# A change to a kernel

A Trainium2 kernel in Tile. Each change is traced through the code before it is run; then its result is given, and at the end why.

## The reference

~~~python
import numpy as np
import jax
import jax.numpy as jnp
def _softmax(x, axis=-1):
    return jax.nn.softmax(x, axis=axis)
def _gelu(x):
    return jax.nn.gelu(x, approximate=True)
def _silu(x):
    return jax.nn.silu(x)
def _sigmoid(x):
    return jax.nn.sigmoid(x)
def _layernorm(x, axis=-1, eps=1e-5):
    m = jnp.mean(x, axis=axis, keepdims=True)
    v = jnp.var(x, axis=axis, keepdims=True)
    return (x - m) / jnp.sqrt(v + eps)
def _scatter_add(tgt, idx, src, axis=0):
    return tgt.at[idx].add(src)
def _segment_sum(src, seg, n):
    return jax.ops.segment_sum(src, seg, n)
kernel_name = 'mk_adj_preln_d1_adj_256_ff77d3'
def setup_inputs(seed: int = 0):
    np.random.seed(seed)
    _w = jnp.asarray
    def _rec_inputs():
        import jax
        import jax.numpy as jnp
        _gk = jax.random.key(seed)
        x = 7.22e-05 + 1 * jax.random.normal(jax.random.fold_in(_gk, 1), (64, 256, 256), jnp.float32)
        _a = jax.random.bernoulli(jax.random.fold_in(_gk, 2), 0.0625, (64, 256, 256))
        _a = jnp.logical_or(_a, jnp.swapaxes(_a, -1, -2))
        _a = jnp.logical_or(_a, jnp.eye(256, dtype=bool))
        _af = _a.astype(jnp.float32)
        adj = _af
        return x, adj
    x, adj = _rec_inputs()
    def _L0_gnn_setup():
        import jax, jax.numpy as jnp
        import numpy as np
        from jax import lax
        DIM = 256
        EPS = 1e-05
        def _bn(h, g, b, m, v):
            scale = g / jnp.sqrt(v + EPS)
            return h * scale[None, :, None] + (b - m * scale)[None, :, None]
        def _conv1d(h, w, pad):
            return lax.conv_general_dilated(h, w, window_strides=(1,), padding=[(pad, pad)], dimension_numbers=('NCH', 'OIH', 'NCH'))
        key = jax.random.key(seed)
        ks = jax.random.split(key, 16)
        bs, n, d = (16, 2048, DIM)
        s = 0.05
        return {'x': jax.random.normal(ks[0], (bs, n, d), jnp.float32), 'mask': jnp.ones((bs, n, n), jnp.float32), 'w_se': jax.random.normal(ks[1], (3, d), jnp.float32) * s, 'b_se': jnp.zeros((3,), jnp.float32), 'conv1_w': jax.random.normal(ks[2], (d, d, 1), jnp.float32) * s, 'bn1_g': jnp.ones((d,), jnp.float32), 'bn1_b': jnp.zeros((d,), jnp.float32), 'bn1_m': jnp.zeros((d,), jnp.float32), 'bn1_v': jnp.ones((d,), jnp.float32), 'conv2_w': jax.random.normal(ks[3], (d, d, 17), jnp.float32) * s, 'bn2_g': jnp.ones((d,), jnp.float32), 'bn2_b': jnp.zeros((d,), jnp.float32), 'bn2_m': jnp.zeros((d,), jnp.float32), 'bn2_v': jnp.ones((d,), jnp.float32), 'w_msg': jax.random.normal(ks[4], (d, d), jnp.float32) * s, 'b_msg': jnp.zeros((d,), jnp.float32), 'w_ih': jax.random.normal(ks[5], (3 * d, 2 * d), jnp.float32) * s, 'b_ih': jnp.zeros((3 * d,), jnp.float32), 'w_hh': jax.random.normal(ks[6], (3 * d, d), jnp.float32) * s, 'b_hh': jnp.zeros((3 * d,), jnp.float32)}
    _L0_gnn_all = _L0_gnn_setup()
    _L0_gnn_in = {k: v for k, v in _L0_gnn_all.items() if k in ('w_se', 'b_se', 'conv1_w', 'bn1_g', 'bn1_b', 'bn1_m', 'bn1_v', 'conv2_w', 'bn2_g', 'bn2_b', 'bn2_m', 'bn2_v', 'w_msg', 'b_msg', 'w_ih', 'b_ih', 'w_hh', 'b_hh', )}
    del _L0_gnn_all
    return {
        "x": x,
        "adj": adj,
        "L0_gnn_w_se": _L0_gnn_in["w_se"],
        "L0_gnn_b_se": _L0_gnn_in["b_se"],
        "L0_gnn_conv1_w": _L0_gnn_in["conv1_w"],
        "L0_gnn_bn1_g": _L0_gnn_in["bn1_g"],
        "L0_gnn_bn1_b": _L0_gnn_in["bn1_b"],
        "L0_gnn_bn1_m": _L0_gnn_in["bn1_m"],
        "L0_gnn_bn1_v": _L0_gnn_in["bn1_v"],
        "L0_gnn_conv2_w": _L0_gnn_in["conv2_w"],
        "L0_gnn_bn2_g": _L0_gnn_in["bn2_g"],
        "L0_gnn_bn2_b": _L0_gnn_in["bn2_b"],
        "L0_gnn_bn2_m": _L0_gnn_in["bn2_m"],
        "L0_gnn_bn2_v": _L0_gnn_in["bn2_v"],
        "L0_gnn_w_msg": _L0_gnn_in["w_msg"],
        "L0_gnn_b_msg": _L0_gnn_in["b_msg"],
        "L0_gnn_w_ih": _L0_gnn_in["w_ih"],
        "L0_gnn_b_ih": _L0_gnn_in["b_ih"],
        "L0_gnn_w_hh": _L0_gnn_in["w_hh"],
        "L0_gnn_b_hh": _L0_gnn_in["b_hh"],
    }
def reference(x, adj, L0_gnn_w_se, L0_gnn_b_se, L0_gnn_conv1_w, L0_gnn_bn1_g, L0_gnn_bn1_b, L0_gnn_bn1_m, L0_gnn_bn1_v, L0_gnn_conv2_w, L0_gnn_bn2_g, L0_gnn_bn2_b, L0_gnn_bn2_m, L0_gnn_bn2_v, L0_gnn_w_msg, L0_gnn_b_msg, L0_gnn_w_ih, L0_gnn_b_ih, L0_gnn_w_hh, L0_gnn_b_hh):
    import jax
    import jax.numpy as jnp
    def _L0_gnn_ref(x, mask, w_se, b_se, conv1_w, bn1_g, bn1_b, bn1_m, bn1_v, conv2_w, bn2_g, bn2_b, bn2_m, bn2_v, w_msg, b_msg, w_ih, b_ih, w_hh, b_hh):
        import jax, jax.numpy as jnp
        import numpy as np
        from jax import lax
        DIM = 256
        EPS = 1e-05
        def _bn(h, g, b, m, v):
            scale = g / jnp.sqrt(v + EPS)
            return h * scale[None, :, None] + (b - m * scale)[None, :, None]
        def _conv1d(h, w, pad):
            return lax.conv_general_dilated(h, w, window_strides=(1,), padding=[(pad, pad)], dimension_numbers=('NCH', 'OIH', 'NCH'))
        d = x.shape[-1]
        xc = jnp.transpose(x, (0, 2, 1))
        h = _bn(_conv1d(xc, conv1_w, 0), bn1_g, bn1_b, bn1_m, bn1_v)
        h = jax.nn.relu(h)
        h = _bn(_conv1d(h, conv2_w, 8), bn2_g, bn2_b, bn2_m, bn2_v)
        x_conv = jnp.transpose(jax.nn.relu(h + xc), (0, 2, 1))
        s = x @ w_se.T + b_se
        sq = jnp.sum(s * s, axis=-1)
        dist = sq[:, :, None] + sq[:, None, :] - 2.0 * jnp.einsum('bnd,bmd->bnm', s, s)
        A = jnp.exp(-dist) * mask
        msg = jax.nn.relu(x @ w_msg.T + b_msg)
        x_nmp = jnp.einsum('bnm,bmd->bnd', A, msg)
        x_in = jnp.concatenate([x_conv, x_nmp], axis=-1)
        gi = x_in @ w_ih.T + b_ih
        gh = x @ w_hh.T + b_hh
        gi_r, gi_z, gi_n = (gi[..., :d], gi[..., d:2 * d], gi[..., 2 * d:])
        gh_r, gh_z, gh_n = (gh[..., :d], gh[..., d:2 * d], gh[..., 2 * d:])
        r = jax.nn.sigmoid(gi_r + gh_r)
        z = jax.nn.sigmoid(gi_z + gh_z)
        nn_ = jnp.tanh(gi_n + r * gh_n)
        return (1.0 - z) * nn_ + z * x
    h = jnp.maximum(_layernorm(x, axis=-1), 0.0)
    x = x + _L0_gnn_ref(h, adj, L0_gnn_w_se, L0_gnn_b_se, L0_gnn_conv1_w, L0_gnn_bn1_g, L0_gnn_bn1_b, L0_gnn_bn1_m, L0_gnn_bn1_v, L0_gnn_conv2_w, L0_gnn_bn2_g, L0_gnn_bn2_b, L0_gnn_bn2_m, L0_gnn_bn2_v, L0_gnn_w_msg, L0_gnn_b_msg, L0_gnn_w_ih, L0_gnn_b_ih, L0_gnn_w_hh, L0_gnn_b_hh)
    return x
~~~

## The kernel

This version passes the check below. Parts that the changes do not touch are left out, as marked.

~~~python
from collections import deque
from contextlib import ExitStack
import cmath
import math
import numpy as np
import concourse.bass as bass
import concourse.tile as tile
from concourse import mybir
from concourse.masks import make_identity
from concourse._compat import with_exitstack
FP = mybir.dt.float32
U16 = mybir.dt.uint16
AF = mybir.ActivationFunctionType
ALU = mybir.AluOpType
LN_EPS = 1e-5
BN_EPS = 1e-5
R2 = math.sqrt(0.5)
C8, T8 = math.cos(math.pi / 8), math.tan(math.pi / 8)
C16, T16 = math.cos(math.pi / 16), math.tan(math.pi / 16)
C5, T5 = math.cos(5 * math.pi / 16), math.tan(5 * math.pi / 16)
class Slots:
    def __init__(self, t, A, n, E):
        self.t = t.rearrange("p (a c n e) -> p a c n e", a=A, c=2, n=n)
    def among(self, a, b):
        s = Slots.__new__(Slots)
        s.t = self.t[:, a:b]
        return s
    def __call__(self, c, s, n=1, step=1):
        if c is None:
            v = self.t.rearrange("p a c n e -> p (a c) n e")
        else:
            v = self.t[:, :, c]
        return v[:, :, s:s + step * (n - 1) + 1:step, :]
class Fft:
    def __init__(self, vector, scalar):
        self.v, self.a = vector, scalar
    def stt(self, out, x, s, y):
        self.v.scalar_tensor_tensor(out, x, s, y, op0=ALU.mult, op1=ALU.add)
    def add(self, out, x, y):
        self.v.tensor_add(out, x, y)
    def sub(self, out, x, y):
        self.v.tensor_sub(out, x, y)
    def scale(self, x, s):
        self.a.mul(x, x, s)
    def odd(self, V, T, S):
        q = [self.sub(T(None, 0, 2), V(None, 6, 2), V(None, 2, 2)),
             self.add(T(None, 2, 2), V(None, 6, 2), V(None, 2, 2)),
             self.stt(V(None, 6, 2), T(None, 0, 2), -R2, V(None, 4, 2)),
             self.stt(V(None, 2, 2), T(None, 2, 2), -R2, V(None, 0, 2)),
             self.stt(V(None, 4, 2), T(None, 0, 2), R2, V(None, 4, 2)),
             self.stt(V(None, 0, 2), T(None, 2, 2), R2, V(None, 0, 2))]
        for h in (0, 2):
            q += [self.stt(T(None, h), V(None, h + 1), -T8, V(None, h + 5)),
                  self.stt(T(None, h + 1), V(None, h + 5), T8, V(None, h + 1))]
        for h in (0, 2):
            re, im, s = (T(None, h), T(None, h + 1), 1) if h == 0 else (T(None, h + 1), T(None, h), -1)
            q += [self.stt(V(None, h + 5), re, -s * C8, V(None, h + 4)),
                  self.stt(V(None, h + 1), im, -C8, V(None, h)),
                  self.stt(V(None, h + 4), re, s * C8, V(None, h + 4)),
                  self.stt(V(None, h), im, C8, V(None, h))]
        for h, t in ((0, T16), (2, T5)):
            q += [self.stt(T(0, h, 2), V(1, h, 2), -t, V(1, h + 4, 2)),
                  self.stt(T(1, h, 2), V(1, h + 4, 2), t, V(1, h, 2))]
        for h in range(4):
            c = C16 if h < 2 else C5
            re, im, s = (T(0, h), T(1, h), 1) if h % 2 == 0 else (T(1, h), T(0, h), -1)
            q += [self.stt(V(1, h + 4), re, -s * c, V(0, h + 4)),
                  self.stt(V(1, h), im, -c, V(0, h)),
                  self.stt(V(0, h + 4), re, s * c, V(0, h + 4)),
                  self.stt(V(0, h), im, c, V(0, h))]
        return q + [self.add(S(None, 0, 4), V(None, 4, 4), V(None, 0, 4))]
    def even(self, U, PT, T):
        return [self.add(PT(None, 0, 4), U(None, 4, 4), U(None, 0, 4)),
                self.sub(U(None, 0, 4), U(None, 4, 4), U(None, 0, 4)),
                self.add(T(None, 0, 2), PT(None, 0, 2), PT(None, 2, 2)),
                self.sub(PT(None, 2, 2), PT(None, 0, 2), PT(None, 2, 2)),
                self.sub(T(None, 2), U(None, 1), U(None, 3)),
                self.add(T(None, 3), U(None, 1), U(None, 3)),
                self.add(PT(None, 0), T(None, 0), T(None, 1)),
                self.sub(PT(None, 1), T(None, 0), T(None, 1)),
                self.stt(U(None, 1), T(None, 2), -R2, U(None, 0)),
                self.stt(U(None, 3), T(None, 3), -R2, U(None, 2)),
                self.stt(U(None, 0), T(None, 2), R2, U(None, 0)),
                self.stt(U(None, 2), T(None, 3), R2, U(None, 2)),
                self.sub(T(0, 0), PT(1, 2), PT(1, 3)),
                self.add(T(0, 1), PT(1, 2), PT(1, 3)),
                self.stt(T(1, 0, 2), U(1, 2, 2), -T8, U(1, 0, 2)),
                self.stt(T(1, 2, 2), U(1, 0, 2), T8, U(1, 2, 2)),
                self.stt(PT(1, 2), T(0, 0), -R2, PT(0, 2)),
                self.stt(PT(1, 3), T(0, 1), -R2, PT(0, 3)),
                self.stt(PT(0, 2), T(0, 0), R2, PT(0, 2)),
                self.stt(PT(0, 3), T(0, 1), R2, PT(0, 3)),
                self.stt(U(1, 0), T(1, 0), -C8, U(0, 0)),
                self.stt(U(1, 2), T(1, 2), -C8, U(0, 2)),
                self.stt(U(1, 1), T(1, 3), C8, U(0, 1)),
                self.stt(U(1, 3), T(1, 1), -C8, U(0, 3)),
                self.stt(U(0, 0), T(1, 0), C8, U(0, 0)),
                self.stt(U(0, 2), T(1, 2), C8, U(0, 2)),
                self.stt(U(0, 1), T(1, 3), -C8, U(0, 1)),
                self.stt(U(0, 3), T(1, 1), C8, U(0, 3)),
                self.add(U(1, 7), PT(0, 0), PT(1, 0)),
                self.sub(PT(1, 0), PT(0, 0), PT(1, 0)),
                self.add(U(None, 6), PT(None, 2), PT(None, 3)),
                self.add(U(0, 7), PT(0, 1), PT(1, 1)),
                self.add(U(None, 4, 2), U(None, 0, 2), U(None, 2, 2))]
    def branch_back(self, Y, T, h):
        t = T5 if h else T16
        b = h // 2
        d = (lambda c, s, n=1: T(c, s, n))
        q = [self.sub(d(0, 0, 2), Y(0, h, 2), Y(1, h, 2)),
             self.sub(d(0, 2, 2), Y(0, h + 4, 2), Y(1, h + 4, 2)),
             self.add(Y(0, h, 2), Y(0, h, 2), Y(1, h, 2)),
             self.add(Y(0, h + 4, 2), Y(0, h + 4, 2), Y(1, h + 4, 2)),
             self.stt(Y(1, h, 2), d(0, 2, 2), t, d(0, 0, 2)),
             self.stt(Y(1, h + 4, 2), d(0, 0, 2), -t, d(0, 2, 2))]
        q += [self.sub(T(0, 0, 2), Y(0, h, 2, 4), Y(0, h + 1, 2, 4)),
              self.sub(T(1, 0), Y(1, h), Y(1, h + 5)),
              self.add(T(1, 1), Y(1, h + 4), Y(1, h + 1)),
              self.add(Y(0, h, 2, 4), Y(0, h, 2, 4), Y(0, h + 1, 2, 4)),
              self.add(Y(1, h), Y(1, h), Y(1, h + 5)),
              self.sub(Y(1, h + 4), Y(1, h + 4), Y(1, h + 1)),
              self.stt(Y(None, h + 1), T(None, 1), T8, T(None, 0)),
              self.stt(Y(None, h + 5), T(None, 0), -T8, T(None, 1))]
        return q
    def odd_back(self, Y, T):
        q = []
        for c, ro in ((0, 1.0), (1, C5 / C16)):
            q += [self.stt(T(c, 0), Y(c, 2), -ro, Y(c, 0)),
                  self.stt(T(c, 2), Y(c, 6), -ro, Y(c, 4)),
                  self.stt(T(c, 1), Y(c, 7), -ro, Y(c, 1)),
                  self.stt(T(c, 3), Y(c, 3), ro, Y(c, 5)),
                  self.stt(Y(c, 0), Y(c, 2), ro, Y(c, 0)),
                  self.stt(Y(c, 4), Y(c, 6), ro, Y(c, 4)),
                  self.stt(Y(c, 1), Y(c, 7), ro, Y(c, 1)),
                  self.stt(Y(c, 5), Y(c, 3), -ro, Y(c, 5))]
        q += [self.add(Y(None, 2, 2), T(None, 0, 2), T(None, 2, 2)),
              self.sub(Y(None, 6, 2), T(None, 2, 2), T(None, 0, 2))]
        return q
    def odd_factors(self, Y):
        return [self.scale(Y(c, s, 2, 4), f) for c, s, f in (
            (0, 1, C8), (1, 0, C16), (1, 1, C16 * C8), (0, 2, R2), (0, 3, R2 * C8), (1, 2, R2 * C16),
            (1, 3, R2 * C16 * C8))]
# ... lines 143 to 156 left out
    def q_factors(self, Y):
        return [self.scale(Y(c, s, 2, 2), f) for c, s, f in ((0, 1, R2), (1, 0, C8), (1, 1, R2 * C8))]
    def p_back(self, Y, T):
        return [self.sub(T(0, 0), Y(1, 4), Y(0, 4)),
# ... lines 161 to 171 left out
                self.sub(Y(0, 6, 2), T(0, 0, 2), Y(0, 6, 2))]
    def join(self, Yu, Yv, T, part):
        yu, yv, t = (lambda s, v=v: v(None, s, 4).rearrange("p (o g) n e -> p o g (n e)", o=2)[:, :, part]
                     for v in (Yu, Yv, T))
        return [self.add(t(0), yu(4), yu(0)),
                self.sub(yu(4), yu(4), yu(0)),
                self.sub(yv(0), t(0), yv(0)),
                self.sub(yv(4), yu(4), yv(4))]
WIDTH = {FP: 4, U16: 2}
class Task:
    __slots__ = ("engine", "call", "cost", "size", "preds", "succs", "late", "first", "begin", "done")
    def __init__(self, engine, call, cost, size, first):
        self.engine, self.call, self.cost, self.size, self.first = engine, call, cost, size, first
        self.preds, self.succs, self.late = set(), [], math.inf
class Proxy:
    def __init__(self, rec, name):
        self.rec, self.name = rec, name
    def __getattr__(self, op):
        return lambda *args, **kw: self.rec.record(self.name, op, args, kw)
class Recorder:
    LANES = 8
    TURN = 1.9
    CALM = 20.0
    LAG = {"tensor": 0.25, "vector": 0.14, "scalar": 0.16, "gpsimd": 0.2, "sync": 0.0}
    OWN = {"tensor": 0.0, "vector": 0.12, "scalar": 0.12, "gpsimd": 0.1, "sync": 0.0}
    def __init__(self, nc):
        self.nc, self.tasks, self.live, self.masks = nc, [], {}, {}
        self.first, self.planned, self.dma = None, 0, 2.3
        self.lanes = [deque([0.0] * self.LANES) for _ in range(2)]
        self.free = dict.fromkeys(self.LAG, 0.0)
        self.last, self.behind = {}, None
        for name in ("tensor", "vector", "scalar", "gpsimd", "sync"):
            setattr(self, name, Proxy(self, name))
# ... lines 205 to 233 left out
    def run(self, ap):
        n = WIDTH[ap.dtype]
        for step, count in reversed(list(ap.ap)):
            if step * WIDTH[ap.dtype] != n and count > 1:
                break
            n *= count
        return n
    def share(self, *aps):
        dims = [next((n for _, n in ap.ap if n > 1), 1) for ap in aps]
        return max(k for k in range(1, 17) if all(n % k == 0 for n in dims))
# ... lines 244 to 246 left out
        m, keep = self.mask(ap), []
# ... lines 248 to 264 left out
        size = 0
# ... lines 266 to 304 left out
    def lag(self, u, v):
        return 0.0 if u.size else (self.OWN if u.engine == v.engine else self.LAG)[u.engine]
    def cost(self, t):
        return 3.2 + t.size if t.size else t.cost
    def plan(self, fixed=False):
# ... lines 310 to 327 left out
        def enable(k):
            at = max((T[p].done + self.lag(T[p], T[k]) for p in T[k].preds), default=0.0)
            ready[T[k].engine].append((at, k))
# ... lines 331 to 336 left out
        def when(e, at, t):
            now = max(free[e], at)
            if t.size:
                now = max(now, self.lanes[e == "gpsimd"][0])
                if e != "gpsimd" and self.pace + self.CALM < t.late < math.inf:
                    now = max(now, self.dma - 1.0)
            return now
# ... lines 344 to 377 left out
        return order
    def emit(self, fixed=False):
        for k in self.plan(fixed):
            self.tasks[k].call()
ROOTS = [cmath.exp(1j * math.pi * (f + 8 * h + 16 * c) / 16) for f in (1, 5) for c in (0, 1) for h in (0, 1)]
ROOTS += [cmath.exp(1j * math.pi * (f + 8 * c) / 8) for c in (0, 1) for f in (1, 5)]
ROOTS += [cmath.exp(1j * math.pi * (1 + 4 * c) / 4) for c in (0, 1)] + [1j]
def filter_points(bins, taps):
    cols = []
    for n in bins:
        z = [(ROOTS[n] if n < 15 else 1.0) ** (taps - 1 - t) for t in range(taps)]
        if n < 15:
            cols += [[v.real for v in z], [v.imag - v.real for v in z], [-v.real - v.imag for v in z]]
        else:
            cols += [[1.0] * taps, [(-1.0) ** (taps - 1 - t) for t in range(taps)]]
    return np.array(cols, np.float64).T
# ... lines 394 to 412 left out
):
    nc = Recorder(tc.nc)
    P = 128
    B, N, D = x.shape
    G = 2
    GB = 8
    PB = GB // G
    NB = B // GB
    NP = B // G
    DC = D // P
    MC = N // P
    W = G * N
    TAPS = c2_wT.shape[1]
    SE = se_wT.shape[1]
    KD = 3 * SE
    Q = 32
    L = 16
    NW = N // L
    BINS = 16
    assert DC == 2 and MC == 2 and W == 512 and B % GB == 0 and KD <= Q
    assert TAPS == L + 1 and NW == 16
    const = ctx.enter_context(tc.tile_pool(name="const", bufs=1))
    psum = ctx.enter_context(tc.tile_pool(name="psum", bufs=1, space=bass.MemoryType.PSUM))
    dram = ctx.enter_context(tc.tile_pool(name="dram", bufs=1, space=bass.MemoryType.DRAM))
    ctx.enter_context(tc.nc.allow_non_contiguous_dma(reason="vectors with channels on partitions"))
    ctx.enter_context(tc.manual_schedule())
    class Ring:
        def __init__(self, tiles):
            self.tiles, self.n = list(tiles), -1
        def __call__(self):
            self.n += 1
            return self.tiles[self.n % len(self.tiles)]
    def keep(name, *dims):
        return const.tile([P, *dims], FP, name=name)
    SL = GB * DC * L * NW
    Ut, Vt = (keep(n, SL) for n in ("U", "V"))
    PTt, Svt, Tt = (keep(n, SL // 2) for n in ("PT", "Sv", "T"))
    fft = Fft(nc.vector, nc.scalar)
    ident = keep("ident", P)
    make_identity(tc.nc, ident)
    neg_half = keep("neg_half", G * MC)
    nc.gpsimd.memset(neg_half, -0.5)
    w_ih = keep("w_ih", 2 * DC, 3 * D)
    w_hh = keep("w_hh", DC, 3 * D)
    w_c1 = keep("w_c1", DC, D)
    w_msg = keep("w_msg", DC, D + SE)
    b_msg = keep("b_msg", D + SE)
    Z = keep("z", 2, G * MC, Q)
    ZT = keep("zT", (1 + MC) * P)
    h1 = keep("h1", G * DC, L, NW + 2)
    x_rows, adj_rows = keep("x", G * MC, D), keep("adj", G * MC, N)
    e_tile, msg_tile = keep("e", G, MC, N), keep("msg", G, MC, D + SE)
    hts = Ring(keep(f"hT{k}", DC, W) for k in range(6))
    st, mv, rstd, shift = (Ring(keep(f"{name}{k}", *dims) for k in range(2)) for name, dims in (
        ("st", (G * MC, 6)), ("mv", (G * MC, 2)), ("rstd", (G * MC,)), ("shift", (G * MC,))))
    SLOTS = 9
    WARM = 24
    slots = [keep(f"wb{k}", DC, D) for k in range(SLOTS)]
    aux = Ring(psum.tile([P, W], FP, name=f"aux{k}") for k in range(4))
    acc = Ring(psum.tile([P, 2, W], FP, name=f"acc{k}") for k in range(2))
    stage_ctx = ExitStack()
    stage = stage_ctx.enter_context(tc.tile_pool(name="stage", bufs=1))
    adjh = keep("adjh", 2 * MC * W // 2).bitcast(U16).rearrange("p (k w) -> p k w", w=W)
    IN = ("h", "xc", "xn")
    U, V = (Slots(t, GB * DC, L // 2, NW) for t in (Ut, Vt))
    PT, Sv, T = (Slots(t, GB * DC, L // 4, NW) for t in (PTt, Svt, Tt))
    Yu = V
    def rows(t, g):
        return t[g].rearrange("(b h c) d -> h b (c d)", h=L // 2, c=MC)
    def row_tile(t, g):
        return t[:, g * MC:(g + 1) * MC, :].rearrange("p c d -> p (c d)")
    def graph(t, g):
        return t[:, g * N:(g + 1) * N]
    def chunk(t, g, c):
        return t[:, g * N + c * P:g * N + (c + 1) * P]
    SPARE = {k + 1: t[:, SL // 4:] for k, t in enumerate((Tt, Svt, PTt))}
    X, ADJ, HT, XNM, STATS = {}, {}, {}, {}, {}
    def load_rows(t, src, i, eng, rows=rows):
        for g in range(G):
            eng.dma_start(out=row_tile(t, g), in_=rows(src, G * i + g))
    def blocks(t, g):
        return t[g].rearrange("(b h c) d -> b h (c d)", h=L // 2, c=MC)
    def load_x(i, eng=nc.sync):
        if i >= NP:
            return
        X[i] = SPARE[i].rearrange("p (q d) -> p q d", d=D) if i in SPARE else x_rows
        load_rows(X[i], x, i, eng, blocks if i <= PB else rows)
    BY_DMA = 4
    ADJD = {}
    def turn_adj(i):
        if i >= NP:
            return
        nc.sync.dma_start_transpose(out=halves, in_=adj[G * i:G * (i + 1)].rearrange("g n m -> (g n) m").bitcast(U16))
        ADJD[i] = halves_d()
        nc.sync.dma_start(out=ADJD[i].rearrange("k p n -> p k n"), in_=halves)
    def load_adj(i, eng=nc.gpsimd):
        if i >= NP:
            return
        if i < BY_DMA:
            load_rows(adj_rows, adj, i, eng)
            return
        for q in range(2 * MC):
            v = ADJD[i].rearrange("k (a h q) n -> q h (k a) n", a=2 * MC, h=L // 2)
            nc.sync.dma_start(out=adjh[:, q], in_=v[q])
    def join_adj(i):
        if not BY_DMA <= i < NP:
            return
        v = adj_rows.bitcast(U16).rearrange("p (g c) (n j) -> p j c g n", g=G, j=2)
        u = adjh.rearrange("p (c j) (g n) -> p j c g n", j=2, g=G)
        for j in range(2):
            nc.scalar.copy(v[:, j], u[:, j])
    halves_d = Ring(dram.tile([2 * MC, P, W], U16, name=f"halves_d{k}") for k in range(6))
    KG = P // TAPS
    NG = -(-P // KG)
    FULL = NG - 1
    MAIN = KG * TAPS // 16 * 16
    PARTS = [(0, FULL // 6), (FULL // 6, FULL // 3), (FULL // 3, FULL)]
    PASSES = [range(0, 6), range(6, 12), range(12, 16)]
    taps = stage.tile([KG * TAPS, NG, DC, D], FP, name="taps")
    evicted = Ring(stage.tile([P, W], FP, name=f"fo{k}") for k in range(8))
    bank_points = [filter_points(p, TAPS) for p in PASSES]
    points = [stage.tile([P, KG * f.shape[1]], FP, name=f"points{n}") for n, f in enumerate(bank_points)]
    def load_taps(dc, a, b, eng):
        v = c2_wT[dc * P + a * KG:dc * P + b * KG].rearrange("(g k) t o -> (k t) g o", k=KG)
        eng.dma_start(out=taps[:MAIN, a:b, dc, :], in_=v[:MAIN])
    def load_last_taps(dc, eng):
        v = c2_wT[dc * P:dc * P + FULL * KG].rearrange("(g k) t o -> (k t) g o", k=KG)
        eng.dma_start(out=taps[MAIN:KG * TAPS, :FULL, dc, :], in_=v[MAIN:])
    def load_last_group(dc, eng):
        last = c2_wT[dc * P + FULL * KG:(dc + 1) * P]
        eng.dma_start(out=taps[:last.shape[0] * TAPS, FULL, dc, :], in_=last.rearrange("k t o -> (k t) o"))
    def load_points(n, eng):
        f = bank_points[n]
        m = np.zeros((P, KG, f.shape[1]), np.float32)
        for k in range(KG):
            m[k * TAPS:(k + 1) * TAPS, k] = f
        eng.dma_start(out=points[n], in_=tc.nc.inline_tensor(m.reshape(P, -1), name=f"points{n}").ap())
    ROWS = {}
    def load_vectors(name, srcs, eng):
        n = [v.shape[0] // P for v in srcs]
        t = const.tile([sum(n), P], FP, name=f"{name}_rows")
        for j, v in enumerate(srcs):
            a = sum(n[:j])
            eng.dma_start(out=t[a:a + n[j]], in_=v.rearrange("(k p) -> k p", p=P))
        ROWS[name] = t, n
    nc.first = 0
    nc.gpsimd.memset(e_tile[:, 0], 0.0)
    load_vectors("bn1", bn1, nc.gpsimd)
    load_vectors("bn2", bn2 + [ih_b, hh_b], nc.gpsimd)
    nc.scalar.dma_start(out=w_c1, in_=c1_wT.rearrange("(k p) o -> p k o", p=P))
    for j in range(PB):
        load_x(j)
    load_points(0, nc.scalar)
    for dc, eng in ((0, nc.sync), (1, nc.scalar)):
        load_taps(dc, *PARTS[0], eng)
        load_last_taps(dc, eng)
    for n in range(1, len(PASSES)):
        load_points(n, nc.scalar)
    for part in PARTS[1:]:
        load_taps(0, *part, nc.sync)
        load_taps(1, *part, nc.scalar)
    load_last_group(0, nc.sync)
    load_last_group(1, nc.scalar)
    nc.first = None
    nc.gpsimd.memset(Z, 0.0)
    nc.gpsimd.memset(Z[:, 0, :, 2 * SE:KD], 1.0)
    nc.gpsimd.memset(Z[:, 1:, :, SE:2 * SE], 1.0)
    nc.gpsimd.memset(h1, 0.0)
    nc.scalar.activation(keep("unused", 1), neg_half[:, :1], AF.Relu)
    mm, transpose = nc.tensor.matmul, (lambda p, v: nc.tensor.transpose(p, v, ident))
    p = aux()
    for _ in range(WARM):
        mm(p[:, :P], e_tile[:, 0, 0, :P], e_tile[:, 0, 0, :P], start=True, stop=True)
    def columns(name):
        t, n = ROWS[name]
        k = sum(n)
        p = aux()
        nc.tensor.transpose(p[:, :k], t, ident[:k, :k])
        c = keep(f"{name}_columns", k)
        nc.vector.tensor_copy(c, p[:, :k])
        return [c[:, sum(n[:j]):sum(n[:j + 1])] for j in range(len(n))]
    def stats(i):
        if i >= NP:
# ... lines 596 to 606 left out
    def norm(i):
        stats(i)
        for j in range(G * MC):
            nc.vector.tensor_scalar(X[i][:, j, :], X[i][:, j, :], STATS[i][1][:, j, 0:1], STATS[i][2][:, j:j + 1],
                                    ALU.subtract, ALU.mult)
    def fold_bn(params, name, factor=1.0):
        g, b, m, v = params
        scale, shift = keep(f"{name}_scale", DC), keep(f"{name}_shift", DC)
        nc.vector.tensor_scalar(scale, v, BN_EPS, None, ALU.add)
        nc.gpsimd.tensor_tensor(scale, scale, neg_half[:, :DC], ALU.pow)
        nc.vector.tensor_mul(scale, scale, g)
        nc.vector.tensor_mul(shift, m, scale)
        nc.vector.tensor_sub(shift, b, shift)
        if factor != 1.0:
            nc.vector.tensor_scalar(scale, scale, factor, None, ALU.mult)
        return scale, shift
    def transpose_h(i):
        HT[i] = hts()
        for dc in range(DC):
            p = aux()
            for j in range(G * MC):
                transpose(chunk(p, j // MC, j % MC), X[i][:, j, dc * P:(dc + 1) * P])
            t = HT[i][:, dc, :].rearrange("p (q h b) -> p q h b", h=L // 2, b=NW)
            u = p.rearrange("p (q b h) -> p q h b", h=L // 2, b=NW)
            if i == 0:
# ... lines 632 to 634 left out
    HP = P // 2
    def turn_h(i):
        if i >= NP:
            return
        h = hh.bitcast(FP).rearrange("p k (q d) -> p k q d", d=HP)
        for q in range(G * MC):
            nc.scalar.activation(h[:, :, q], X[i][:, q, :].rearrange("p (k d) -> p k d", d=HP), AF.Relu,
                                 scale=STATS[i][2][:, q:q + 1], bias=STATS[i][3][:, q:q + 1])
        nc.sync.dma_start_transpose(out=halves.rearrange("p k (q n) -> p (k q) n", n=P),
                                    in_=hh.bitcast(FP).rearrange("p k d -> p (k d)").bitcast(U16))
        load_x(i + 1)
    def sort_h(i):
        if i >= NP:
            return
        for j in range(2):
            for k in range(2):
                nc.sync.dma_start(out=hh[k * HP:(k + 1) * HP, j::2, :], in_=halves[j::2, k::2, :])
    def join_h(i):
        if i >= NP:
            return
        HT[i] = hts()
        v = HT[i].bitcast(U16).rearrange("p c (n j) -> p j c n", j=2)
        u = hh.rearrange("p (c j) n -> p j c n", j=2)
        for j in range(2):
            nc.scalar.copy(v[:, j], u[:, j])
    def conv1(i, both=None):
# ... lines 661 to 663 left out
        qs = [p[:, o] if both else aux() for o in range(DC)]
        for o, q in enumerate(qs):
            for k in range(DC):
                mm(q, w_c1[:, k, o * P:(o + 1) * P], HT[i][:, k, :], start=(k == 0), stop=(k == DC - 1))
        for o, q in enumerate(qs):
            v = h1.rearrange("p (g o) s b -> p o g s b", o=DC)[:, o, :, :, 1:1 + NW]
            u = q.rearrange("p (g s b) -> p g s b", g=G, b=NW)
            if i == 0:
                nc.vector.tensor_scalar(v, u, s1[:, o:o + 1], h1_shift[:, o:o + 1], ALU.mult, ALU.add)
# ... lines 673 to 675 left out
    def split(i):
        if i >= NP:
            return
        j = i % PB
        hv = h1.rearrange("p a (c h) b -> p (a c) h b", c=2)
        A = slice(2 * G * j * DC, 2 * G * (j + 1) * DC)
        for s, b in ((4, 0), (0, 1)):
            a, bb = hv[:, :, s:s + 4, b:b + NW], hv[:, :, s:s + 4, b + 1:b + 1 + NW]
            fft.sub(V(None, s, 4)[:, A], a, bb)
            fft.add(U(None, s, 4)[:, A], a, bb)
    def forward(k, kinds=(0, 1)):
        a = GB * DC // 2
        u, v, pt, sv, t = (s.among(k * a, (k + 1) * a) for s in (U, V, PT, Sv, T))
        if 0 in kinds:
            fft.odd(v, t, sv)
        if 1 in kinds:
            fft.even(u, pt, t)
    filt = [dram.tile([P, f.shape[1], DC, D], FP, name=f"filt{n}") for n, f in enumerate(bank_points)]
    def filters(p, m, g, eng):
        kinds = filt[m].shape[1]
        size = min(KG, P - g * KG)
        for dc in range(DC):
            mm(p[:size * kinds, dc * D:(dc + 1) * D], points[m][:size * TAPS, :size * kinds],
               taps[:size * TAPS, g, dc, :], start=dc == 0, stop=True, skip_group_check=True)
        t = evicted()
        nc.scalar.copy(t[:size * kinds], p[:size * kinds])
        eng.dma_start(
            out=filt[m][g * KG:g * KG + size].rearrange("k t c o -> (k t) (c o)"), in_=t[:size * kinds])
    free = deque(range(SLOTS))
    WB = deque()
    TURNS = []
    for m in range(0, BINS // 2, 2):
        TURNS += [(n, 0) for n in range(2 * m, 2 * m + 4)]
        for n in range(2 * m, 2 * m + 4, 2):
            TURNS += [(k, kind) for kind in (1, 2) for k in (n, n + 1) if (k, kind) != (BINS - 1, 2)]
    pending = deque()
    def load_kinds(count=SLOTS):
        for _ in range(count):
            if not (free and pending):
                return
            n, kind = pending.popleft()
            WB.append((free.popleft(), n, kind))
            m = n // len(PASSES[0])
            nc.sync.dma_start(out=slots[WB[-1][0]], in_=filt[m][:, 3 * (n - PASSES[m][0]) + kind])
    def operands(n):
        if n < 8:
            c, h = n // 2 % 2, n // 4 * 2 + n % 2
            return Sv(c, h), V(c, 4 + h), V(c, h)
        if n < 12:
            c, h = (n - 8) // 2, n % 2
            return U(c, 4 + h), U(c, h), U(c, 2 + h)
        if n < 14:
            return U(n - 12, 6), PT(n - 12, 2), PT(n - 12, 3)
        if n == 14:
            return U(0, 7), PT(0, 1), PT(1, 1)
        return U(1, 7), PT(1, 0), None
    OPEN = {}
    def product(p, n, kind, start):
        k, a, b = WB.popleft()
        assert (a, b) == (n, kind)
        for o in range(DC):
            for c in range(DC):
                mm(p[:, (n % 2 * DC + o) * P:(n % 2 * DC + o + 1) * P], slots[k][:, c, o * P:(o + 1) * P],
                   operands(n)[kind][:, c::DC, 0, :], start=start and not (o or c), stop=c == DC - 1,
                   skip_group_check=True)
        free.append(k)
        load_kinds(2)
    def begin(m):
        p = OPEN[m] = acc()
        for n in (2 * m, 2 * m + 1):
            product(p[:, 0], n, 0, n % 2 == 0)
        nc.scalar.copy(p[:, 1], p[:, 0])
    def complete(m):
        p = OPEN.pop(m)
        for kind in (1, 2):
            for n in (2 * m, 2 * m + 1):
                if operands(n)[kind] is not None:
                    product(p[:, 2 - kind], n, kind, False)
        re, im = (p[:, c].rearrange("p (n a e) -> p a n e", n=2, e=NW) for c in range(2))
        if m < 4:
            nc.scalar.copy(Yv(m % 2, m // 2 * 2, 2), re)
            nc.scalar.copy(Yv(m % 2, 4 + m // 2 * 2, 2), im)
        elif m < 6:
            nc.scalar.copy(Yu(m - 4, 0, 2), re)
# ... lines 760 to 769 left out
    def xcv(j, o):
        return Yvt[:, (o * GB + G * j) * N:(o * GB + G * (j + 1)) * N]
    def join(i):
        j = i % PB
        fft.join(Yu, Yv, T, slice(2 * G * j, 2 * G * (j + 1)))
        for o in range(DC):
            v = xcv(j, o)
            nc.vector.scalar_tensor_tensor(v, v, s2[:, o:o + 1], HT[i][:, o, :], op0=ALU.mult, op1=ALU.add)
            nc.scalar.activation(v, v, AF.Relu, bias=h2_shift[:, o:o + 1])
    def message(i):
        if i >= NP:
            return
        for g in range(G):
            for c in range(MC):
                p = aux()
                for k in range(DC):
                    mm(p[:, :D + SE], chunk(HT[i][:, k], g, c), w_msg[:, k, :], start=(k == 0), stop=(k == DC - 1))
                nc.vector.tensor_add(msg_tile[:, g, c], p[:, :D + SE], b_msg)
        s = msg_tile[:, :, :, D:]
        flat = s.rearrange("p g c s -> p (g c) s")
        nc.scalar.mul(Z[:, 0, :, :SE], flat, -2.0)
        nc.scalar.activation(Z[:, 0, :, SE:2 * SE], flat, AF.Square)
        nc.scalar.copy(Z[:, 1, :, :SE], flat)
        nc.scalar.activation(Z[:, 1, :, 2 * SE:KD], flat, AF.Square)
        for g in range(G):
            nc.scalar.activation(msg_tile[:, g, :, :D], msg_tile[:, g, :, :D], AF.Relu)
# ... lines 796 to 806 left out
    def affinity(i):
        if i >= NP:
            return
        for g in range(G):
            for c in range(MC):
                q = g * MC + c
                p = aux()
                rows_q = slice(q * Q, q * Q + KD)
                mm(p[:, :N], ZT[rows_q, :P], ZT[rows_q, P:], start=True, stop=True)
                nc.scalar.activation(e_tile[:, g, c], p[:, :N], AF.Exp, scale=-1.0)
        for g in range(G):
            for c in range(MC):
                e = e_tile[:, g, c].rearrange("p (c h b) -> p c h b", c=MC, b=NW)
                nc.vector.tensor_mul(e, e, adj_rows[:, g * MC + c].rearrange("p (b h c) -> p c h b", c=MC, b=NW))
        if i < BY_DMA:
            at = adjh.bitcast(FP).rearrange("p a n -> p (a n)").rearrange("p (g c n) -> p g c n", g=G, c=MC)
            for g in range(G):
                q = aux()
                for c in range(MC):
                    for r in range(MC):
                        transpose(q[:, c * N + r * P:c * N + (r + 1) * P], e_tile[:, g, r, c * P:(c + 1) * P])
                nc.scalar.copy(at[:, g].rearrange("p c n -> p (c n)"), q)
        if i + 1 < BY_DMA:
            load_adj(i + 1)
    def aggregate(i):
        if i >= NP:
            return
        XNM[i] = xnms()
        at = e_tile
        if i < BY_DMA:
            at = adjh.bitcast(FP).rearrange("p a n -> p (a n)").rearrange("p (g c n) -> p g c n", g=G, c=MC)
        for dc in range(DC):
            p = aux()
            for g in range(G):
                for c in range(MC):
                    mm(graph(p, g), msg_tile[:, g, c, dc * P:(dc + 1) * P], at[:, g, c, :],
                       start=(c == 0), stop=(c == MC - 1))
            nc.scalar.activation(XNM[i][:, dc, :], p, AF.Copy)
    SUM, ROLE = {}, {}
    def block(i, name, c, g):
        if name == "h":
            return HT[i][:, c, g * N:(g + 1) * N]
        if name == "xn":
            return XNM[i][:, c, g * N:(g + 1) * N]
        o = (c * GB + G * (i % PB) + g) * N
        return Yvt[:, o:o + N]
    def roles():
        if len(free) == SLOTS:
            ROLE.clear()
            for r in ("ah", "axn", "axc", "bh", "bxn", "bxc", "e", "tz0", "tz1"):
                ROLE[r] = free.popleft()
    def give(*names):
        for r in names:
            free.append(ROLE.pop(r))
    def two(t):
        return t.rearrange("p c d -> p (c d)").rearrange("p (j n) -> p j n", n=N)
    def corners(i, name):
        if name == "xc":
            v = Yvt.rearrange("p (q n) -> p q n", n=N)
            q = G * (i % PB)
            return v[:, q:q + GB + 2:GB + 1], v[:, q + 1:q + 2]
        v = (HT if name == "h" else XNM)[i].rearrange("p c (g n) -> p (c g) n", n=N)
        return v[:, 0:4:3], v[:, 1:2]
    def sums(i, name):
        t = SUM[i, name] = [two(slots[ROLE[r + name]]) for r in "ab"]
        v, w = corners(i, name)
        nc.vector.tensor_add(t[0], v, w.to_broadcast([P, 2, N]))
        for k, u in ((0, block(i, name, 1, 1)), (1, block(i, name, 1, 0))):
            nc.vector.tensor_add(t[1][:, k], t[0][:, 0] if k == 0 else t[1][:, 0], u)
    def weight(gate, name, c, m):
        w, k = (w_hh, c) if name == "h" else (w_ih, (DC if name == "xn" else 0) + c)
        return w[:, k, gate * D + m * P:gate * D + (m + 1) * P]
    def extra(gate, name, n):
        return w_x[:, n, IN.index(name), gate]
# ... lines 881 to 895 left out
    RZ = ((0, 0, ("h", "xn", "xc")), (1, 1, ("h", "xn", "xc")))
    NH = ((0, 2, ("xn", "xc")), (1, 2, ("h",)))
    def part(p, k, i, unit, start=False):
        terms = [(half, gate, name) for name in ("h", "xn", "xc") for half, gate, names in unit if name in names]
        for n, (half, gate, name) in enumerate(terms):
            w, v = factors(k, i, gate, name)
            mm(p[:, half * N:(half + 1) * N], w, v, start=start and n == 0, stop=n >= len(terms) - 2,
               skip_group_check=True)
# ... lines 904 to 906 left out
            def at(c, m):
                return v[:, :, c].rearrange("p s (y f) -> p s y f", y=3)[:, :, :, m * P:(m + 1) * P]
# ... lines 909 to 915 left out
    def seven(i, unit, opened):
        A = acc()
        part(A[:, 0], 1, i, unit, True)
        E = acc()
# ... lines 920 to 933 left out
    def halfs(p, k):
        return p[:, :, k * N:(k + 1) * N]
    def pieces(t):
        return t.rearrange("p (g n) -> p g n", n=N)
    def gates(i, between=None):
        tr, gn = tr_tile, gn_tile
        tz = [slots[ROLE[f"tz{dc}"]].rearrange("p c d -> p (c d)") for dc in range(DC)]
        def rz(dc, p):
            for gate, t in ((0, tr[:, dc]), (1, tz[dc])):
                nc.scalar.activation(pieces(t), halfs(p, gate), AF.Tanh,
                                     bias=b_rz[:, gate * DC + dc:gate * DC + dc + 1], scale=0.5 - dc)
        def n(dc, p):
            g = gn[:, dc]
            nc.scalar.activation(pieces(g), halfs(p, 1), AF.Identity,
                                 bias=b_hh[:, 2 * DC + dc:2 * DC + dc + 1], scale=1.0 - 2 * dc)
            nc.vector.scalar_tensor_tensor(g, tr[:, dc], 1.0, g, op0=ALU.add, op1=ALU.mult)
            nc.vector.scalar_tensor_tensor(pieces(g), pieces(g), 0.5, halfs(p, 0), op0=ALU.mult,
                                           op1=ALU.subtract if dc else ALU.add)
            nc.scalar.activation(g, g, AF.Tanh, bias=b_ih[:, 2 * DC + dc:2 * DC + dc + 1])
            d = tr[:, dc]
            nc.vector.tensor_sub(d, HT[i][:, dc], g)
            nc.vector.scalar_tensor_tensor(d, tz[dc], 1.0, d, op0=ALU.add, op1=ALU.mult)
            nc.vector.scalar_tensor_tensor(d, d, 0.5, g, op0=ALU.mult, op1=ALU.add)
            if i + 1 < NP:
                u = d.bitcast(U16).rearrange("p (n j) -> p j n", j=2)
                for j in range(2):
                    nc.scalar.copy(back.bitcast(U16).rearrange("p (c j n) -> p c j n", c=DC, j=2)[:, dc, j], u[:, j])
        seven(i, RZ, rz)
        if between:
            between()
        seven(i, NH, n)
    def finish(i):
        if i + 1 < NP:
            t = gn_tile.rearrange("p c n -> p (c n)").bitcast(U16)
            nc.sync.dma_start_transpose(out=t.rearrange("p (k n) -> p k n", n=P), in_=back.bitcast(U16))
            if i % PB < PB - 1:
                deliver(i)
            return
        for g in range(G):
            p = aux()
            for c in range(MC):
                for dc in range(DC):
                    transpose(p[:, c * D + dc * P:c * D + (dc + 1) * P], chunk(tr_tile[:, dc], g, c))
            nc.vector.tensor_add(row_tile(x_rows, g), p, row_tile(x_rows, g))
            nc.sync.dma_start(out=rows(out, G * i + g), in_=row_tile(x_rows, g))
    def deliver(i):
        y = back.rearrange("p (q d) -> p q d", d=D)
        t = gn_tile.rearrange("p c n -> p (c n)").bitcast(U16)
        v = y.bitcast(U16).rearrange("p q (c d j) -> p j c q d", c=DC, j=2)
        u = t.rearrange("p (c j q d) -> p j c q d", j=2, c=DC, d=P)
        for j in range(2):
            nc.scalar.copy(v[:, j], u[:, j])
        for g in range(G):
            nc.gpsimd.dma_start(out=row_tile(y, g), in_=rows(x, G * i + g), accum_op=ALU.add)
            nc.gpsimd.dma_start(out=rows(out, G * i + g), in_=row_tile(y, g))
    FIRST = PARTS[1][1]
    steps = deque((m, g) for g in range(FIRST) for m in range(len(PASSES)))
    steps.extend((m, g) for m in range(len(PASSES)) for g in range(FIRST, NG))
    banks = [0]
    def filter_steps(n):
        for _ in range(n):
            banks[0] += 1
            p = acc()[:, 0] if banks[0] % 3 == 0 else aux()
            filters(p, *steps.popleft(), nc.gpsimd if len(steps) % 2 else nc.sync)
    norm(0)
    bn1 = columns("bn1")
    s1, h1_shift = fold_bn(bn1, "bn1")
    for j in range(PB):
        if j > 0:
            norm(j)
        transpose_h(j)
        conv1(j, True)
        split(j)
        filter_steps((1, 2, 3, 3)[j])
    *bn2, b_ih, b_hh = columns("bn2")
    s2, h2_shift = fold_bn(bn2, "bn2", 1.0 / L)
    b_rz = keep("b_rz", 2 * DC)
    nc.vector.tensor_add(b_rz, b_ih[:, :2 * DC], b_hh[:, :2 * DC])
    nc.vector.tensor_scalar(b_rz, b_rz, 0.5, None, ALU.mult)
    nc.gpsimd.dma_start(out=w_msg[:, :, D:], in_=se_wT.rearrange("(k p) s -> p k s", p=P))
    for t, v in ((b_msg[:, :D], msg_b), (b_msg[:, D:], se_b)):
        nc.gpsimd.dma_start(out=t, in_=bass.AP(tensor=v.tensor, offset=v.offset, ap=[[0, P], [1, v.shape[0]]]))
    nc.sync.dma_start(out=w_msg[:, :, :D], in_=msg_wT.rearrange("(k p) o -> p k o", p=P))
    load_adj(0, nc.sync)
    load_x(PB)
    forward(0)
    forward(1)
    filter_steps(len(steps) - (NG - FIRST) - 4)
    pending.extend(TURNS)
    load_kinds()
    message(0)
    filter_steps(8)
    embed(0)
    filter_steps(4)
    affinity(0)
    filter_steps(len(steps))
    nc.emit()
    stage_ctx.close()
    late = ctx.enter_context(tc.tile_pool(name="late", bufs=1, reuse_waits="tile"))
    Yvt = late.tile([P, SL], FP, name="Yv")
    Yv = Slots(Yvt, GB * DC, L // 2, NW)
    w_x = late.tile([P, 3, len(IN), 3, P], FP, name="w_x")
    xnms = Ring(late.tile([P, DC, W], FP, name=f"xnm{k}") for k in range(2))
    gn_tile, tr_tile = (late.tile([P, DC, W], FP, name=n) for n in ("gn", "tr"))
    back = late.tile([P, DC * W], FP, name="back")
    hh, halves = (late.tile([P, 2 * MC, W], U16, name=n) for n in ("hh", "halves"))
    for b in range(NB):
        i = b * PB
        nxt = i + PB
        if b > 0:
            finish(i - 1)
        begin(0)
        begin(1)
        complete(0)
        if b > 0:
            embed(i)
        complete(1)
        fft.branch_back(Yv, T, 0)
        begin(2)
        if b > 0:
            affinity(i)
            load_adj(i + 1)
            give("tz0", "tz1")
        begin(3)
        complete(2)
        complete(3)
        if b == 0:
            norm(nxt)
        fft.branch_back(Yv, T, 2)
        fft.odd_back(Yv, T)
        aggregate(i)
        begin(4)
        begin(5)
        if b > 0:
            join_adj(i + 1)
        else:
            nc.gpsimd.dma_start(out=w_hh, in_=hh_wT.rearrange("(k p) o -> p k o", p=P))
            nc.gpsimd.dma_start(out=w_ih, in_=ih_wT.rearrange("(k p) o -> p k o", p=P))
            weight_sums()
        complete(4)
        message(i + 1)
        complete(5)
        fft.q_back(Yu, T)
        fft.odd_factors(Yv)
        begin(6)
        begin(7)
# ... lines 1080 to 1117 left out
        def between():
            affinity(i + 2)
            join_h(nxt + 1)
            stats(nxt + 2)
# ... lines 1122 to 1133 left out
        def between():
            join_h(nxt + 2)
            join_adj(i + 3)
            message(i + 3)
            stats(nxt + 3)
# ... lines 1139 to 1148 left out
        def between():
            affinity(i + 3)
            join_h(nxt + 3)
            conv1(nxt + 3)
            split(nxt + 3)
            if b + 1 < NB:
                forward(1)
            stats(nxt + 4)
# ... lines 1157 to 1167 left out
        def between():
            join_adj(nxt)
            message(nxt)
# ... lines 1171 to 1176 left out
def kernel(**inputs):
# ... lines 1178 to 1203 left out
    for name, v in layout.items():
        v = _np.ascontiguousarray(v)
        arrays[f"in_{name}_dram"] = v
        a[name] = nc.dram_tensor(f"in_{name}_dram", v.shape, _mybir.dt.from_np(v.dtype), kind="ExternalInput").ap()
    out = nc.dram_tensor("out_0_dram", x.shape, _mybir.dt.from_np(_np.dtype("float32")), kind="ExternalOutput").ap()
# ... lines 1209 to 1216 left out
~~~

## The check

Each version is built for the chip and then run in the instruction-level simulator with its race detector on. The run must end, and the outputs must be finite and agree with the reference within bounds. A version can fail by a data race, a semaphore race, a deadlock, NaN or inf, wrong values, a read of memory that it has not written, or a refusal by the build. The simulator fills memory that was never written with NaN and refuses most reads of bytes that still belong to an earlier tile. Tile gives a tile its slot at its first write; tiles of one tag take their slots in the order in which the code first writes them, while other ready work may be reordered; a deadlock over slots is found when the kernel is built.

## Change 1, to the kernel above

~~~diff
--- before.py
+++ after.py
@@ -466,7 +466,7 @@
     st, mv, rstd, shift = (Ring(keep(f"{name}{k}", *dims) for k in range(2)) for name, dims in (
         ("st", (G * MC, 6)), ("mv", (G * MC, 2)), ("rstd", (G * MC,)), ("shift", (G * MC,))))
     SLOTS = 9
-    WARM = 24
+    WARM = 35
     slots = [keep(f"wb{k}", DC, D) for k in range(SLOTS)]
     aux = Ring(psum.tile([P, W], FP, name=f"aux{k}") for k in range(4))
     acc = Ring(psum.tile([P, 2, W], FP, name=f"acc{k}") for k in range(2))
@@ -474,6 +474,8 @@
     stage = stage_ctx.enter_context(tc.tile_pool(name="stage", bufs=1))
     adjh = keep("adjh", 2 * MC * W // 2).bitcast(U16).rearrange("p (k w) -> p k w", w=W)
     IN = ("h", "xc", "xn")
+    Yvt = keep("Yv", SL)
+    Yv = Slots(Yvt, GB * DC, L // 2, NW)
     U, V = (Slots(t, GB * DC, L // 2, NW) for t in (Ut, Vt))
     PT, Sv, T = (Slots(t, GB * DC, L // 4, NW) for t in (PTt, Svt, Tt))
     Yu = V
@@ -528,10 +530,14 @@
     MAIN = KG * TAPS // 16 * 16
     PARTS = [(0, FULL // 6), (FULL // 6, FULL // 3), (FULL // 3, FULL)]
     PASSES = [range(0, 6), range(6, 12), range(12, 16)]
+    KINDS = 3 * BINS
+    LAST = P - FULL * KG
     taps = stage.tile([KG * TAPS, NG, DC, D], FP, name="taps")
-    evicted = Ring(stage.tile([P, W], FP, name=f"fo{k}") for k in range(8))
+    evicted = Ring(Yvt[:, k * W:(k + 1) * W] for k in range(8))
     bank_points = [filter_points(p, TAPS) for p in PASSES]
-    points = [stage.tile([P, KG * f.shape[1]], FP, name=f"points{n}") for n, f in enumerate(bank_points)]
+    bank_points.append(filter_points(range(BINS), TAPS))
+    points = [stage.tile([P, (KG if n < len(PASSES) else LAST) * f.shape[1]], FP, name=f"points{n}")
+              for n, f in enumerate(bank_points)]
     def load_taps(dc, a, b, eng):
         v = c2_wT[dc * P + a * KG:dc * P + b * KG].rearrange("(g k) t o -> (k t) g o", k=KG)
         eng.dma_start(out=taps[:MAIN, a:b, dc, :], in_=v[:MAIN])
@@ -543,8 +549,8 @@
         eng.dma_start(out=taps[:last.shape[0] * TAPS, FULL, dc, :], in_=last.rearrange("k t o -> (k t) o"))
     def load_points(n, eng):
         f = bank_points[n]
-        m = np.zeros((P, KG, f.shape[1]), np.float32)
-        for k in range(KG):
+        m = np.zeros((P, KG if n < len(PASSES) else LAST, f.shape[1]), np.float32)
+        for k in range(m.shape[1]):
             m[k * TAPS:(k + 1) * TAPS, k] = f
         eng.dma_start(out=points[n], in_=tc.nc.inline_tensor(m.reshape(P, -1), name=f"points{n}").ap())
     ROWS = {}
@@ -566,7 +572,7 @@
     for dc, eng in ((0, nc.sync), (1, nc.scalar)):
         load_taps(dc, *PARTS[0], eng)
         load_last_taps(dc, eng)
-    for n in range(1, len(PASSES)):
+    for n in range(1, len(PASSES) + 1):
         load_points(n, nc.scalar)
     for part in PARTS[1:]:
         load_taps(0, *part, nc.sync)
@@ -690,9 +696,10 @@
             fft.odd(v, t, sv)
         if 1 in kinds:
             fft.even(u, pt, t)
-    filt = [dram.tile([P, f.shape[1], DC, D], FP, name=f"filt{n}") for n, f in enumerate(bank_points)]
+    filt = dram.tile([P, KINDS, DC, D], FP, name="filt")
+    kept = [slice(3 * r[0], 3 * r[0] + bank_points[n].shape[1]) for n, r in enumerate(PASSES + [range(BINS)])]
     def filters(p, m, g, eng):
-        kinds = filt[m].shape[1]
+        kinds = bank_points[m].shape[1]
         size = min(KG, P - g * KG)
         for dc in range(DC):
             mm(p[:size * kinds, dc * D:(dc + 1) * D], points[m][:size * TAPS, :size * kinds],
@@ -700,7 +707,7 @@
         t = evicted()
         nc.scalar.copy(t[:size * kinds], p[:size * kinds])
         eng.dma_start(
-            out=filt[m][g * KG:g * KG + size].rearrange("k t c o -> (k t) (c o)"), in_=t[:size * kinds])
+            out=filt[g * KG:g * KG + size, kept[m]].rearrange("k t c o -> k t (c o)"), in_=t[:size * kinds])
     free = deque(range(SLOTS))
     WB = deque()
     TURNS = []
@@ -715,8 +722,7 @@
                 return
             n, kind = pending.popleft()
             WB.append((free.popleft(), n, kind))
-            m = n // len(PASSES[0])
-            nc.sync.dma_start(out=slots[WB[-1][0]], in_=filt[m][:, 3 * (n - PASSES[m][0]) + kind])
+            nc.sync.dma_start(out=slots[WB[-1][0]], in_=filt[:, 3 * n + kind])
     def operands(n):
         if n < 8:
             c, h = n // 2 % 2, n // 4 * 2 + n % 2
@@ -988,7 +994,8 @@
             nc.gpsimd.dma_start(out=rows(out, G * i + g), in_=row_tile(y, g))
     FIRST = PARTS[1][1]
     steps = deque((m, g) for g in range(FIRST) for m in range(len(PASSES)))
-    steps.extend((m, g) for m in range(len(PASSES)) for g in range(FIRST, NG))
+    steps.extend((m, g) for m in range(len(PASSES)) for g in range(FIRST, FULL))
+    steps.append((len(PASSES), FULL))
     banks = [0]
     def filter_steps(n):
         for _ in range(n):
@@ -1030,8 +1037,6 @@
     nc.emit()
     stage_ctx.close()
     late = ctx.enter_context(tc.tile_pool(name="late", bufs=1, reuse_waits="tile"))
-    Yvt = late.tile([P, SL], FP, name="Yv")
-    Yv = Slots(Yvt, GB * DC, L // 2, NW)
     w_x = late.tile([P, 3, len(IN), 3, P], FP, name="w_x")
     xnms = Ring(late.tile([P, DC, W], FP, name=f"xnm{k}") for k in range(2))
     gn_tile, tr_tile = (late.tile([P, DC, W], FP, name=n) for n in ("gn", "tr"))
~~~

### Trace

1. The diff, hunk by hunk.
   - `WARM = 35`: 11 more warm-up matmuls into one `aux` bank.
   - `Yvt` and `Yv` move from the pool `late` to `const`, under `keep("Yv", SL)`.
   - `KINDS`, `LAST`: new constants. `evicted` becomes eight slices of `Yvt` instead of eight `fo{k}` tiles. `bank_points` and `points` gain a fourth entry.
   - `load_points`: width KG or LAST.
   - The prologue loads `points` 1 to 3.
   - `filt`: one DRAM tile `[P, KINDS, DC, D]` and slices `kept`. `filters` writes a slice of it.
   - `load_kinds` reads `filt[:, 3 * n + kind]`.
   - `steps`: groups FIRST to FULL-1 per pass, then one closing step `(3, 18)`.
   - The late definition of `Yvt` is deleted.

2. Constants. TAPS is 17, KG is 128 // 17 = 7, NG is 19, FULL is 18 and LAST is 128 - 126 = 2. `PARTS` is (0,3), (3,6), (6,18), so FIRST is 6. `bank_points` widths are 18, 18, 11 and 45 + 2 = 47. SL is 8·2·16·16 = 4096 floats, or 16 KiB per partition.

3. The warm-up matmuls. `mm(p[:, :P], e_tile[:, 0, 0, :P], ..., start=True, stop=True)` reads zeros that `nc.gpsimd.memset(e_tile[:, 0], 0.0)` wrote. Each one overwrites, and all run on one engine, so the count changes no value. Closed.

4. Space. The stage pool loses eight 2 KiB tiles and gains 94·4 = 376 bytes. Its new content is 38912 + 504 + 504 + 308 + 376 = 40604 bytes. The late pool without `Yv` is 13824 + 8192 + 8192 + 4096 + 8192 = 42496, and with it was 58880. The old stage was 56612. In both versions late is the larger of the two, and `const` gains exactly the 16384 that late gives up. The peak is unchanged apart from padding. Closed.

5. Eviction slices. `Yvt[:, k * W:(k + 1) * W]` for k = 7 ends at 4096 = SL, so all eight fit. Could a `Yv` write in the main loop overtake a store out of a slice? Both touch the same tile under the same name, and Tile tracks write-after-read on a tile's accesses. The first `Yv` write, `nc.scalar.copy(Yv(m % 2, ...), re)` in `complete(0)`, therefore waits for the stores. `Yvt` is not read before that except by those stores, and each store reads only `t[:size * kinds]`, which the copy just wrote. Closed.

6. The fourth `points` entry. `m` is `[128, 2, 47]`, filled at rows 0-16 for k = 0 and 17-33 for k = 1, then reshaped to 94 columns, which matches the tile. For `(3, 18)`, `size` is 2 and `kinds` is 47. The matmul takes `points[3][:34, :94]` and `taps[:34, 18, dc, :]`, which `load_last_group` fills with 2·17 = 34 rows. The output is 94 partitions by 256 columns per dc, one bank in all. The second dc has no start flag. The Trainium skill's PSUM page says a first matmul clears the bits of the whole bank over the written quadrants, so dc = 1 meets clear bits in its own columns and overwrites. Closed.

7. The store's shapes. The destination is `filt[g*7:g*7+7, kept[m]]` as `[7, 18, 512]`, and the source is `[126, 512]`. Is a 3-D DRAM side against a 2-D SBUF side legal? `load_rows` pairs `row_tile` of `[128, 512]` with `rows` of `[8, 16, 512]`, and `deliver` stores that way too. The element counts agree: 126 = 7·18, 77 = 7·11 and 94 = 2·47. `kept` is 0:18, 18:36, 36:47 and 0:47, so column 3n + kind is right for every bin; bin 15 uses 45 and 46. Column 47 is never written, and `TURNS` excludes (15, 2), so it is never read. Closed.

8. Who writes channels 126 and 127 of `filt`? Only group 18 does, since groups 0 to 17 cover channels 0 to 125. In the new `steps`, group 18 occurs once, as the last entry `(3, 18)`. Formerly each pass had its own group 18.

9. The order against the reads. New `steps` has 6·3 + 3·12 + 1 = 55 entries; formerly there were 18 + 39 = 57. The loop over `j` takes 1 + 2 + 3 + 3 = 9, leaving 46. Then `filter_steps(len(steps) - (NG - FIRST) - 4)` takes 46 - 17 = 29, leaving 17. The entries done are the 18 interleaved ones, all 12 of pass 0 and 8 of pass 1. Those left are pass 1 groups 14 to 17, twelve of pass 2, and `(3, 18)`.

10. Next come `pending.extend(TURNS)` and `load_kinds()`. With nine free slots it records nine loads at once: (0,0), (1,0), (2,0), (3,0), (0,1), (1,1), (0,2), (1,2), (2,1). Each is `in_=filt[:, 3 * n + kind]`, all 128 channels. For n = 0, kind = 0 it reads rows 0 to 125, written by pass 0, and rows 126 and 127, which nothing has written at this point.

11. Does a writer come earlier by some other route? The remaining calls are `filter_steps(8)`, `filter_steps(4)` and `filter_steps(len(steps))`, which take 8, 4 and 5. The step `(3, 18)` is the fifth of the last call, so it is recorded after all nine loads. In the old order, 9 + 31 = 40 steps came before the loads, including all 19 groups of pass 0 (18 + 13 = 31 entries end them). The old loads were complete, and the new ones are not.

12. Can the recorder's reordering cure it? `plan` and `mask` are left out. A store recorded after an overlapping load is a write-after-read, and an order that respects recorded dependences keeps the load first. The nine slots then hold whatever lay in rows 126 and 127, and nothing reloads them: `load_kinds(2)` takes later entries of `pending`.

13. Where the bytes go. Partitions 126 and 127 of nine `slots` hold the unwritten fill, NaN in the simulator. `begin(0)` calls `product(p[:, 0], 0, 0, True)`, whose stationary operand `slots[k][:, c, o * P:(o + 1) * P]` contracts over all 128 partitions. Every output of the product is NaN, then copied to `p[:, 1]` and carried into `Yv` and the output. The fill is read by a DMA first, and the NaN shows at the first matmul.

14. Weighing. Steps 3 to 7 close. The fault of steps 8 to 13 is certain on any order that keeps recorded dependences: the first nine filter loads precede the only store of channels 126 and 127. Ordering edges exist, so no race is expected. A never-written byte is filled with NaN, so the expected symptom is NaN on the way; a report naming the unwritten read itself is the near alternative.

Verdict before the run: it produces NaN or inf (chance of passing: 4 in 100).

### Result

The version produced NaN or inf.

~~~text
NonfiniteError: filt_136 has 1024 nan elements, 1.5625%
~~~

## Trying a fix

Steps 8 to 10 found it. The 1024 elements are channels 126 and 127 times DC·D = 512; 1.5625% is 2 of 128 partitions, one load from `filt`. `(3, 18)` must precede `load_kinds()`, so it moves directly behind pass 0.

~~~diff
--- before.py
+++ after.py
@@ -995,6 +995,7 @@
     FIRST = PARTS[1][1]
     steps = deque((m, g) for g in range(FIRST) for m in range(len(PASSES)))
-    steps.extend((m, g) for m in range(len(PASSES)) for g in range(FIRST, FULL))
+    steps.extend((0, g) for g in range(FIRST, FULL))
     steps.append((len(PASSES), FULL))
+    steps.extend((m, g) for m in range(1, len(PASSES)) for g in range(FIRST, FULL))
     banks = [0]
     def filter_steps(n):
~~~

`(3, 18)` becomes entry 31 of 55, and 38 entries precede the nine loads, which need only pass 0 and that step. The later loads follow all 55. Counts, tiles and space stay the same. The risk is a second fault behind the NaN, in the reuse of `Yvt` or the shared `filt`, whose recorded dependences rest on left-out lines; the trace's closed steps make that unlikely. Chance of passing: 90 in 100.

The patched version passed the check.

The patched version passed, so the run confirms the cure in the simulator; it was not run on a chip. The patch cures the fault and gives up nothing of the change: `(len(PASSES), FULL)` stays one step, and only its place in the queue moves. The worry about `Yvt` and the shared `filt`, which rested in part on left-out lines, did not come true in this run. The printed code shows no other place to mend.

## Why change 1 failed

The rule comes from the code: a load must be recorded after every store that fills what it reads. Before the change each pass had its own group 18, and all 19 groups of pass 0 lay within the 40 steps recorded before the first loads.

A chip would be harmed by the failing order: the nine slots would take stale DRAM bytes as weights for two channels, and nothing reloads them before their products.

The trace in hindsight. The trace's forecast was right, and by the real cause. Steps 8 to 11 decided it, and their counts hold on recount.

Step 13 is false in "the NaN shows at the first matmul": the message reports it on `filt` itself, so likely at the load that reads it. The spread of NaN to the output was not seen in the run.

The two outcomes that step 14 weighs partly meet in the message: it is a NaN error, not a refused read, and the tile it names is the one with the unwritten rows. Step 12 rested on the left-out `plan` and `mask`; the result agrees with it. Its "nothing reloads them" holds only up to a slot's first product, after which `product` frees the slot for a later load; that is enough for the fault.

The patched version bears this out: it moves only the closing step and passes.

To carry over. When partial writers of a shared buffer are merged into one step of a work queue, or a step of it is moved, count the queue to each load of that buffer and check that every row the load reads has its writer before it.
